# A change to a kernel

A Trainium2 kernel in raw Bass. Each change is traced through the code before it is run; then its result is given, and at the end why.

## The inputs

The reference program's inputs, by name, type and shape:

~~~text
x: float32 [3125, 256]
src: int32 [50000]
dst: int32 [50000]
edge_type_16: int32 [50000]
edge_weight1: float32 [50000, 1]
L0_gnn_w1: float32 [16, 128, 2, 2]
L0_gnn_loop_w1: float32 [256, 256]
L0_gnn_b1: float32 [256]
L0_gnn_w2: float32 [16, 128, 2, 2]
L0_gnn_loop_w2: float32 [256, 256]
L0_gnn_b2: float32 [256]
L0_ffn_Wr: float32 [256, 8]
L0_ffn_br: float32 [8]
L0_ffn_W1: float32 [8, 256, 256]
L0_ffn_b1: float32 [8, 256]
L0_ffn_g1: float32 [8, 256]
L0_ffn_be1: float32 [8, 256]
L0_ffn_m1: float32 [8, 256]
L0_ffn_v1: float32 [8, 256]
L0_ffn_W2: float32 [8, 256, 256]
L0_ffn_b2: float32 [8, 256]
L0_ffn_g2: float32 [8, 256]
L0_ffn_be2: float32 [8, 256]
L0_ffn_m2: float32 [8, 256]
L0_ffn_v2: float32 [8, 256]
L0_ffn_Wo: float32 [8, 256, 256]
L0_ffn_bo: float32 [8, 256]
L1_gnn_W1: float32 [256, 256]
L1_gnn_b1: float32 [256]
L1_gnn_W2: float32 [256, 256]
L1_gnn_att_src: float32 [256]
L1_gnn_att_dst: float32 [256]
L1_gnn_b2: float32 [256]
L1_ffn_Wr: float32 [256, 8]
L1_ffn_br: float32 [8]
L1_ffn_W1: float32 [8, 256, 512]
L1_ffn_b1: float32 [8, 512]
L1_ffn_W2: float32 [8, 512, 256]
L1_ffn_b2: float32 [8, 256]
L1_ffn_gamma: float32 [256]
L1_ffn_beta: float32 [256]
L2_gnn_W_self: float32 [256, 256]
L2_gnn_W_neigh: float32 [256, 256]
L2_ffn_Wg: float32 [256, 8]
L2_ffn_bg: float32 [8]
L2_ffn_W1: float32 [8, 256, 1024]
L2_ffn_b1: float32 [8, 1024]
L2_ffn_W2: float32 [8, 1024, 256]
L2_ffn_b2: float32 [8, 256]
L3_gnn_W1: float32 [256, 256]
L3_gnn_a1_src: float32 [4, 64]
L3_gnn_a1_dst: float32 [4, 64]
L3_gnn_b1: float32 [256]
L3_gnn_ln_g: float32 [256]
L3_gnn_ln_b: float32 [256]
L3_gnn_W2: float32 [256, 256]
L3_gnn_a2_src: float32 [1, 256]
L3_gnn_a2_dst: float32 [1, 256]
L3_gnn_b2: float32 [256]
L3_ffn_attention_mask: float32 [8, 1, 1, 256]
L3_ffn_wr: float32 [256, 1]
L3_ffn_br: float32 [1]
L3_ffn_w1: float32 [256, 1024]
L3_ffn_b1: float32 [1024]
L3_ffn_w2: float32 [1024, 256]
L3_ffn_b2: float32 [256]
~~~

## The kernel

This version passes the check below. Parts that the changes do not touch are left out, as marked.

~~~python
from contextlib import ExitStack
import numpy as np
import concourse.bass as bass
from concourse import mybir
ALU = mybir.AluOpType
ACT = mybir.ActivationFunctionType
AX = mybir.AxisListType.X
F32 = mybir.dt.float32
BF16 = mybir.dt.bfloat16
I32 = mybir.dt.int32
U32 = mybir.dt.uint32
P = 128
D = 256
DC = D // P
N = 3125
NPT = 125
NT = N // NPT
NPAD = NT * P
E = 50000
# ... lines 20 to 29 stand in the diff
BIG = float(2 ** 100)
MAXK = 32
# ... lines 32 to 38 stand in the diff
    def __call__(self, ins):
        ins.then_inc(self.sem, 1)
        self.n += 1
        self.eng.wait_ge(self.sem, self.n)
def hold(eng, sem, count):
    eng.wait_ge(sem, count)
    eng.sem_inc(Net.passed[eng.engine], 1)
def start(eng, *sems):
    for sem in sems:
        eng.sem_inc(sem, 1)
def ahead(eng, sem, count):
    hold(eng, sem, count + 1)
class LoopChain:
    def __init__(self, eng, sem, i, per):
        self.eng, self.sem, self.i, self.per, self.n = eng, sem, i, per, 0
    def __call__(self, ins):
        ins.then_inc(self.sem, 1)
        self.n += 1
        hold(self.eng, self.sem, self.i * self.per + self.n)
    def all(self, steps):
# ... lines 59 to 61 left out
        hold(self.eng, self.sem, self.i * self.per + self.n)
    def end(self):
# ... lines 64 to 73 left out
            def _(sp):
                for sem in self.sems:
                    sp.sem_clear(sem)
    def sb(self, name, shape, dt=F32):
        return self.ctx.enter_context(self.nc.sbuf_tensor(f"{self.tag}_{name}", shape, dt))
    def sem(self, name):
        self.sems.append(self.ctx.enter_context(self.nc.semaphore(f"{self.tag}_{name}")))
        return self.sems[-1]
# ... lines 82 to 87 left out
def floor125(chain, v, q, tmp, qi, x):
    chain(v.tensor_scalar(qi, x, -62.0, 1.0 / NPT, ALU.add, ALU.mult))
    chain(v.tensor_copy(q, qi))
    chain(v.scalar_tensor_tensor(out=tmp, in0=q, scalar=-float(NPT), in1=x, op0=ALU.mult, op1=ALU.add))
    chain(v.scalar_tensor_tensor(out=q, in0=tmp, scalar=float(NPT), in1=q, op0=ALU.is_ge, op1=ALU.add))
    chain(v.tensor_scalar(tmp, tmp, 0.0, -1.0, ALU.is_lt, ALU.mult))
    chain(v.tensor_tensor(q, q, tmp, ALU.add))
def setup(K):
    nc = K.nc
    with Phase(nc, "setup") as ph:
        loaded, iota_done, consts = ph.sem("loaded"), ph.sem("iota_done"), ph.sem("consts")
        zeroed = ph.sem("zeroed")
        irow = ph.sb("irow", [P, P], I32)
        icol = ph.sb("icol", [P, 1], I32)
        block = ph.block()
        @block.gpsimd
        def _(pool):
            pool.iota(irow[:, :], [[1, P]], base=0, channel_multiplier=0).then_inc(iota_done, 1)
            pool.iota(icol[:, :], [[0, 1]], base=0, channel_multiplier=1).then_inc(iota_done, 1)
        @block.vector
        def _(dve):
            dve.memset(K.x[:, :, :], 0.0).then_inc(zeroed, 1)
            dve.wait_ge(iota_done, 2)
            dve.tensor_copy(K.col_f[:, :], icol[:, :]).then_inc(consts, 1)
            dve.tensor_copy(K.row_f[:, :], irow[:, :]).then_inc(consts, 1)
            dve.tensor_copy(K.row_b[:, :], irow[:, :]).then_inc(consts, 1)
            dve.memset(K.ones[:, :], 1.0).then_inc(consts, 1)
            dve.wait_ge(consts, 4)
            dve.tensor_scalar(K.ident[:, :], K.row_f[:, :], K.col_f[:, 0:1], None, ALU.is_equal).then_inc(consts, 1)
            dve.tensor_scalar(K.ident_b[:, :], K.row_f[:, :], K.col_f[:, 0:1], None, ALU.is_equal).then_inc(consts, 1)
            dve.tensor_scalar(K.before[:, :], K.row_f[:, :], K.col_f[:, 0:1], None, ALU.is_gt).then_inc(consts, 1)
        @block.sync
        def _(sp):
            x_rows = K.inp["x"].rearrange("(t p) d -> p t d", p=NPT)
            sp.wait_ge(zeroed, 1)
            sp.dma_start(K.x[0:112, :, :], x_rows[0:112]).then_inc(loaded, 16)
            sp.dma_start(K.x[112:NPT, :, :], x_rows[112:NPT]).then_inc(loaded, 16)
            sp.wait_ge(loaded, 32)
def sort_edges(K, rec, addr):
    nc = K.nc
    with Phase(nc, "sort") as ph:
        loaded, filled, defaults = ph.sem("loaded"), ph.sem("filled"), ph.sem("defaults")
        step, sums, iota_done = ph.sem("step"), ph.sem("sums"), ph.sem("iota_done")
# ... lines 131 to 133 left out
        dst, src, bkt, rank, tmp, tmp2, one = (
# ... lines 135 to 138 left out
        tiles, ends, offs = ph.sb("tiles", [P, NT]), ph.sb("ends", [P, NT]), ph.sb("offs", [P, NT])
        tiles_i = ph.sb("tiles_i", [P, NT], I32)
# ... lines 141 to 144 left out
        block = ph.block()
        tail = E - (P - 1) * EC
        ps_tot = K.ps[:, 0, 0:NT]
# ... lines 148 to 162 left out
        def _(pool):
            pool.iota(kt_i[:, :], [[1, KT]], base=0, channel_multiplier=0).then_inc(iota_done, 1)
            pool.iota(ecol_i[:, :], [[1, EC]], base=0, channel_multiplier=0).then_inc(iota_done, 1)
            pool.iota(bnum_i[:, :], [[1, NT]], base=0, channel_multiplier=0).then_inc(iota_done, 1)
        @block.tensor
        def _(pe):
            pe.wait_ge(placed, 1)
            pe.matmul(ps_tot, K.ones[:, :], rowtot[:, 0, :], start=True, stop=True).then_inc(sums, 1)
            pe.matmul(ps_before, K.before[:, :], rowtot[:, 0, :], start=True, stop=True).then_inc(sums, 1)
        @block.vector
        def _(dve):
# ... lines 174 to 194 left out
            link(dve.scalar_tensor_tensor(out=rec[:, :, 0], in0=rec[:, :, 1], scalar=float(R), in1=tmp[:, :],
                                          op0=ALU.mult, op1=ALU.add))
            link(dve.scalar_tensor_tensor(out=rec[:, :, 2], in0=bkt[:, :], scalar=-float(NPT), in1=dst[:, :],
                                          op0=ALU.mult, op1=ALU.add))
            link(dve.tensor_copy(rec[:, :, 3], w[:, :]))
            with dve.Fori(0, NT // UN) as i:
# ... lines 201 to 203 left out
                turn.all([dve.tensor_tensor_scan(scan[:, u, :], one[:, :], mine[:, u, :], 0.0, ALU.mult, ALU.add)
                          for u in range(UN)])
                turn.all([dve.tensor_copy(rowtot[:, 0, bass.ds(i * UN, UN)], scan[:, :, EC - 1])]
                         + [dve.tensor_tensor(mine[:, u, :], mine[:, u, :], scan[:, u, :], ALU.mult) for u in range(UN)])
                for u in range(UN):
                    turn(dve.tensor_tensor(rank[:, :], rank[:, :], mine[:, u, :], ALU.add))
# ... lines 210 to 218 stand in the diff
            link(dve.tensor_tensor(offs[:, :], offs[:, :], ps_before, ALU.add))
            with dve.Fori(0, NT // UN) as i:
                turn = LoopChain(dve, lstep2, i, 2 * UN)
# ... lines 222 to 225 left out
                turn.end()
            link(dve.tensor_copy(ti[:, :], rank[:, :]))
            link(dve.tensor_scalar(ti[:, :], ti[:, :], 7, None, ALU.logical_shift_right))
            link(dve.tensor_copy(tmp[:, :], ti[:, :]))
            link(dve.scalar_tensor_tensor(out=rank[:, :], in0=tmp[:, :], scalar=-float(P), in1=rank[:, :],
                                          op0=ALU.mult, op1=ALU.add))
            link(dve.scalar_tensor_tensor(out=rank[:, :], in0=rank[:, :], scalar=float(KT), in1=tmp[:, :],
                                          op0=ALU.mult, op1=ALU.add))
            link(dve.tensor_scalar(ecol[:, :], ecol[:, :], float(KT * P), None, ALU.add))
            link(dve.scalar_tensor_tensor(out=tmp[:, :], in0=bkt[:, :], scalar=float(NT), in1=ecol[:, :],
# ... lines 236 to 239 left out
            with dve.Fori(0, NT - 1) as b:
                hold(dve, step, link.n + b)
                dve.scalar_tensor_tensor(out=dt[:, :], in0=kt[:, :], scalar=ends[:, bass.ds(b, 1)], in1=dt[:, :],
# ... lines 243 to 248 stand in the diff
        step, turned, copied, stored = (ph.sem(n) for n in ("step", "turned", "copied", "stored"))
        loaded, taken = ph.sem("loaded"), ph.sem("taken")
        s_last, s_last_t, s_last_of, s_counted = (ph.sem(n) for n in ("last", "last_t", "last_of", "counted"))
        rec_sb = ph.sb("rec_sb", [P, KT, 4])
        last = ph.sb("last", [NT, KT], BF16)
        whole, src_p = ph.sb("whole", [P, KT], I32), ph.sb("src_p", [P, KT])
        out = ph.sb("out", [CB, 2, 4, P], BF16)
        block = ph.block()
# ... lines 257 to 286 left out
        def _(pe):
            pe.wait_ge(taken, 4)
            pe.wait_ge(step, 4)
            for i, rows in enumerate((src_p, K.slot_dst)):
                for c in range(4):
                    pe.transpose(K.ps[0:CB, i * 4 + c, 0:P], rows[:, c * CB:(c + 1) * CB], K.ident[:, :]).then_inc(turned, 1)
# ... lines 293 to 302 left out
        def _(sp):
            slots = K.rec_dram[0:KT * P, :].rearrange("(p k) c -> p k c", p=P)
            sp.dma_start(rec_sb[:, :, :], slots).then_inc(loaded, 16)
            sp.wait_ge(copied, 8)
            for i in range(2):
                sp.dma_start(K.pair_rows[i].rearrange("(c k) e -> k c e", k=CB), out[:, i, :, :]).then_inc(stored, 16)
            sp.wait_ge(stored, 32)
# ... lines 310 to 312 left out
def relation_tables(K, tag, w_name, loop_name, pre, pre_steps, norm, scatter=None):
    nc = K.nc
    with Phase(nc, tag) as ph:
        loaded, prep, dchain = ph.sem("loaded"), ph.sem("prep"), ph.sem("dchain")
        s_pre, s_tr, s_xt, s_mm = ph.sem("pre"), ph.sem("tr"), ph.sem("xt"), ph.sem("mm")
# ... lines 318 to 327 left out
        s_var, s_rstd, s_free = ph.sem("var"), ph.sem("rstd"), ph.sem("free")
        if scatter is not None:
            scattered = ph.by_rows("scattered", 2)
        block = ph.block()
# ... lines 332 to 336 left out
        def _(sp):
# ... lines 338 to 344 left out
            with sp.Fori(0, NT // UN) as it:
# ... lines 346 to 352 left out
                sp.sem_inc(s_free, 1)
# ... lines 354 to 399 left out
        def _(act):
            start(act, s_xt, ev_act)
            with act.Fori(0, NT // UN) as it:
# ... lines 403 to 405 left out
                for u in range(UN):
# ... lines 407 to 410 left out
                    act.copy(xt[:, u, :, :], ps_t[u % 2].rearrange("p (c f) -> p c f", c=DC)).then_inc(s_xt, 1)
# ... lines 412 to 421 left out
            def _(pool):
                for j in range(EC):
                    pool.indirect_dma_start(K.rec_dram, bass.IndirectOffsetOnAxis(addr[:, j:j + 1], 0),
                                            rec[:, j, :], None).then_inc(scattered[j % 2], 16)
        @block.tensor
        def _(pe):
# ... lines 428 to 430 left out
            with pe.Fori(0, NT // UN) as it:
                for u in range(UN):
# ... lines 433 to 439 left out
                    for q in range(NQ - 1):
# ... lines 441 to 445 left out
                        pe.matmul(K.ps[:, banks[q % 4], :], xt[:, u, c, :],
                                  diag[:, c, rg * 4:rg * 4 + 4, :].rearrange("p r f -> p (r f)"),
                                  start=True, stop=True).then_inc(s_mm, 1)
                    for c in range(DC):
                        mm = pe.matmul(K.ps[:, 6, 0:D], xt[:, u, c, :], w_loop[:, c, :], start=c == 0, stop=c == DC - 1)
                    mm.then_inc(s_mm, 1)
# ... lines 452 to 492 stand in the diff
            if heads > 1:
                hold(dve, gathered[b], (it + 1) * (16 * G))
            for u in range(G):
                k = g * G + u
                dst = K.slot_dst[:, bass.ds(k, 1)]
                if weights is None or heads > 1:
                    ins = dve.tensor_scalar(hot[:, b, u, :], K.row_f[:, :], dst, None, ALU.is_equal)
                else:
                    w = weights[:, bass.ds(k, 1), 0] if heads else weights[:, bass.ds(k, 1)]
                    ins = dve.tensor_scalar(hot[:, b, u, :], K.row_f[:, :], dst, w, ALU.is_equal, ALU.mult)
                ins.then_inc(s_hot, 1)
                if heads > 1:
                    wide = weights[:, bass.ds(k, 1), :].rearrange("p a h -> p (a h)").unsqueeze(2).to_broadcast([P, heads, W // heads])
                    dve.tensor_tensor(heads_of(msg[:, b, u, :], heads), heads_of(rows_in[:, b, u, :], heads), wide,
# ... lines 507 to 568 stand in the diff
    nc = K.nc
    wide = D * len(w_names) if w_names and not gate_cols else gate_cols
    with Phase(nc, tag) as ph:
        loaded, s_stored = ph.sem("loaded"), ph.sem("stored")
        dchain, bchain, s_var, s_rstd = ph.sem("dchain"), ph.sem("bchain"), ph.sem("var"), ph.sem("rstd")
        s_pre, s_tr, s_xt, s_mm = ph.sem("pre"), ph.sem("tr"), ph.sem("xt"), ph.sem("mm")
# ... lines 575 to 581 left out
        tools.vec, tools.mv, tools.ph, tools.xin = vec, mv, ph, xin
# ... lines 583 to 586 left out
        block = ph.block()
# ... lines 588 to 593 left out
        def _(sp):
# ... lines 595 to 603 left out
            if table is not None:
                rows, ready = table
# ... lines 606 to 660 left out
        def _(act):
            start(act, s_xt, s_apost)
            def front(it):
# ... lines 664 to 666 left out
                for u in range(UN):
# ... lines 668 to 675 left out
                    act.copy(to, ps_t[u % 2].rearrange("p (c f) -> p c f", c=DC)).then_inc(s_xt, 1)
# ... lines 677 to 689 left out
        if copy_xt or keep_xn:
            @block.gpsimd
            def _(pool):
                start(pool, s_kept)
                with pool.Fori(0, NT // UN) as it:
                    for u in range(UN):
                        t = it * UN + u
                        if keep_xn:
                            hold(pool, s_pre, t + 1)
                            pool.tensor_copy(K.aux[:, t, :], xin[:, u, :]).then_inc(s_kept, 1)
# ... lines 700 to 703 left out
        def _(pe):
# ... lines 705 to 707 left out
            with pe.Fori(0, NT // UN) as it:
# ... lines 709 to 715 left out
                for u in range(UN if products else 0):
# ... lines 717 to 726 left out
                    mm.then_inc(s_mm, 1)
# ... lines 728 to 744 left out
def dense_experts(K, tag):
    nc = K.nc
    NE = 8
    CH = UN * P
    HF = CH // 2
    with Phase(nc, tag) as ph:
        consts, prep, turned = ph.sem("consts"), ph.sem("prep"), ph.sem("turned")
        w_in = [ph.sem("w_in0"), ph.sem("w_in1")]
        s_one, s_h1, s_two, s_h2, s_out, s_add = (ph.sem(n) for n in ("one", "h1", "two", "h2", "out", "add"))
# ... lines 754 to 761 left out
        block = ph.block()
# ... lines 763 to 770 left out
        def _(sp):
            for i, n in enumerate(order):
                rows = K.inp[f"L0_ffn_{n}"].rearrange("e (c p) -> (e c) p", p=P)
# ... lines 774 to 884 left out
        tiles = bass.ds(it * UN, UN)
# ... lines 886 to 892 left out
def edge_weights(K, tag, heads, self_tiles):
# ... lines 894 to 896 left out
    GE = 20
    NE = KT // GE
    QB = 4
    BK = GE // QB * H
    SB = 4 if H > 1 else GE
    assert NE % 2 == 0 and SB * NT * H <= 512
    with Phase(nc, tag) as ph:
        step, lchain, split = ph.sem("step"), ph.sem("lchain"), ph.sem("split")
        s_hot, s_away, s_raw, s_sel, s_e, s_top, s_red = (
            ph.sem(n) for n in ("hot", "away", "raw", "sel", "e", "top", "red"))
# ... lines 907 to 911 left out
        rows_in, rows_again = [ph.sem(f"rows_in{b}") for b in range(2)], [ph.sem(f"rows_again{b}") for b in range(2)]
# ... lines 913 to 930 left out
        block = ph.block()
        score_src, score_dst = K.score_src[:, :, 0:H], K.score_dst[:, :, 0:H]
# ... lines 933 to 935 left out
        NM = len(ps_max)
        parts = GE // SB
# ... lines 938 to 975 left out
        link = Chain(nc.vector, step)
# ... lines 977 to 1025 left out
        def _(dve):
# ... lines 1027 to 1048 left out
            def sources(chain, it, k):
                tiles = K.src_tile[:, bass.ds((it * 2 + k) * GE, GE)].unsqueeze(2).to_broadcast([P, GE, NT])
# ... lines 1051 to 1143 left out
        def _(pe):
            pe.sem_inc(s_raw, 2)
            pe.sem_inc(s_top, 2 * BK)
            pe.sem_inc(s_back, 2)
# ... lines 1148 to 1161 left out
            def by_rows(it, k, first, end):
# ... lines 1163 to 1166 left out
                for q in range(first, end):
                    j, h = q // H, q % H
                    bank = ps_max[(q + b * BK) % NM]
                    hold(pe, s_red, g * BK + q + 1)
                    pe.matmul(bank, K.ident_b[:, :], away[:, b, j * QB * P:(j + 1) * QB * P], start=True, stop=False,
                              skip_group_check=True)
# ... lines 1173 to 1206 left out
def finish_attention(K, tag, heads, bias_name, relu=False, to_aux=False):
    nc = K.nc
    f = D // heads
    with Phase(nc, tag) as ph:
        loaded, step = ph.sem("loaded"), ph.sem("step")
        bias, total = ph.sb("bias", [P, D]), ph.sb("total", [P, NT, heads])
        block = ph.block()
        @block.sync
        def _(sp):
            sp.dma_start(bias[:, :], K.inp[bias_name].partition_broadcast(P)).then_inc(loaded, 16)
        @block.vector
# ... lines 1218 to 1227 stand in the diff
                dve.scalar_tensor_tensor(out=K.x[:, :, :], in0=K.aux[:, :, :], scalar=0.0, in1=K.x[:, :, :],
                                         op0=ALU.max, op1=ALU.add)
            elif not to_aux:
                dve.tensor_tensor(K.x[:, :, :], K.x[:, :, :], K.aux[:, :, :], ALU.add)
def add_mean(K, tag):
    nc = K.nc
    with Phase(nc, tag) as ph:
        step = ph.sem("step")
        weight = ph.sb("weight", [P, NT])
        block = ph.block()
        @block.vector
        def _(dve):
            link = Chain(dve, step)
            sums = K.acc[:, :, 0:D]
            link(dve.tensor_scalar(weight[:, :], K.degree[:, :], 1.0, None, ALU.max))
            link(dve.reciprocal(weight[:, :], weight[:, :]))
            link(dve.tensor_tensor(sums, sums, weight[:, :].unsqueeze(2).to_broadcast([P, NT, D]), ALU.mult))
            dve.tensor_tensor(K.x[:, :, :], K.x[:, :, :], sums, ALU.add)
def degree_roots(K):
    with Phase(K.nc, "dinv") as ph:
        a, b = ph.sem("a"), ph.sem("b")
        block = ph.block()
        @block.vector
        def _(dve):
            dve.tensor_scalar(K.dinv[:, :], K.degree[:, :], 1.0, None, ALU.add).then_inc(a, 1)
            dve.wait_ge(b, 1)
            dve.reciprocal(K.dinv[:, :], K.dinv[:, :]).then_inc(a, 1)
        @block.scalar
        def _(act):
            act.wait_ge(a, 1)
            act.sqrt(K.dinv[:, :], K.dinv[:, :]).then_inc(b, 1)
# ... lines 1259 to 1263 left out
        block = ph.block()
        @block.sync
        def _(sp):
            sp.dma_start(bias[:, :], K.inp[bias_name].partition_broadcast(P)).then_inc(loaded, 16)
        @block.vector
        def _(dve):
            link = Chain(dve, step)
            link(dve.tensor_tensor(K.x[:, :, :], K.x[:, :, :], K.acc[:, :, 0:D], ALU.add))
            link(dve.tensor_tensor(K.x[:, :, :], K.x[:, :, :], K.loop_out[:, :, :], ALU.add))
            dve.wait_ge(loaded, 16)
            link(dve.tensor_tensor(K.x[:, :, :], K.x[:, :, :], bias[:, :].unsqueeze(1).to_broadcast([P, NT, D]), ALU.add))
def wide_experts(K, tag, turns, pairs, HC, act, load, target, beside=None):
# ... lines 1276 to 1279 left out
    with Phase(nc, tag) as ph:
        w_in = [ph.sem(f"w_in{b}") for b in range(pairs)]
        s_one, s_h, s_out, s_bias, s_add, s_index = (ph.sem(n) for n in ("one", "h", "out", "bias", "add", "index"))
# ... lines 1283 to 1288 left out
        block = ph.block()
# ... lines 1290 to 1292 left out
        def _(sp):
            with sp.Fori(0, turns) as eo:
                for b in range(pairs):
                    ahead(sp, s_add, eo * (pairs * NT))
                    with nc.allow_non_contiguous_dma(reason="biases by partitions"):
                        load(sp, eo, b, w1[:, b, :, :], w2[:, b, :, :], b1[:, b, :], b2[:, b, :], w_in[b])
# ... lines 1299 to 1337 left out
        def _(pe):
            start(pe, s_out)
            with pe.Fori(0, turns) as eo:
                for b in range(pairs):
                    hold(pe, w_in[b], (eo + 1) * 64)
                    with pe.Fori(0, NCH) as ch:
                        n = ((eo * pairs + b) * NCH + ch) * (HC * 2)
                        m = (eo * pairs + b) * NT + ch * UN
                        for hc in range(HC):
                            for half in range(2):
# ... lines 1348 to 1353 left out
                                mm.then_inc(s_one, 1)
                        hold(pe, s_h, n + HC * 2)
                        for u in range(UN):
# ... lines 1357 to 1360 left out
                            mm.then_inc(s_out, 1)
def route_tokens(K, tag):
    nc = K.nc
    NE = 8
    NS = NB_X * TB
    with Phase(nc, tag) as ph:
        step, counted, zeroed, scan = ph.sem("step"), ph.sem("counted"), ph.sem("zeroed"), ph.sem("scan")
        s_mask, s_slots, s_ring, filled, iota_done = (ph.sem(n) for n in ("mask", "slots", "ring", "filled", "iota_done"))
        moved = ph.by_rows("moved", 1)[0]
        ZC = 8
        zero = ph.sb("zero", [P, NS * D // P // ZC])
        real, pad = ph.sb("real", [P, 1]), ph.sb("pad", [P, 1])
        one = ph.sb("one", [P, NT])
        mask, tot, incl, slot, tmp = (ph.sb(n, [P, NT, NE]) for n in ("mask", "tot", "incl", "slot", "tmp"))
        blocks_i, blocks, ends, first = ph.sb("blocks_i", [P, NE], I32), *(ph.sb(n, [P, NE]) for n in ("blocks", "ends", "first"))
        s12, to = ph.sb("s12", [P, 2, NT]), ph.sb("to", [P, 2, NT])
# ... lines 1377 to 1380 left out
        block = ph.block()
        flat = lambda a: a[:, :, :].rearrange("p t e -> p (t e)")
        ps_before, ps_tot = K.ps[:, 0, 0:NT * NE], K.ps[:, 1, 0:NT * NE]
        @block.sync
        def _(sp):
            sp.wait_ge(filled, 1)
            cells = K.sorted_x[0:NS, :].rearrange("(p r) d -> p (r d)", p=P).rearrange("p (k c) -> p k c", k=ZC)
            for i in range(ZC):
                sp.dma_start(cells[:, i, :], zero[:, :]).then_inc(zeroed, 16)
            sp.wait_ge(zeroed, ZC * 16)
        @block.tensor
        def _(pe):
            pe.wait_ge(s_mask, 1)
            pe.matmul(ps_before, K.before[:, :], flat(mask), start=True, stop=True).then_inc(counted, 1)
            pe.matmul(ps_tot, K.ones[:, :], flat(mask), start=True, stop=True).then_inc(counted, 1)
        @block.vector
        def _(dve):
            link = Chain(dve, step)
            dve.memset(zero[:, :], 0.0).then_inc(filled, 1)
# ... lines 1400 to 1464 left out
def sorted_experts(K, tag, load, act, HC):
    nc = K.nc
    QT = TB // P
    with Phase(nc, tag) as ph:
        w_in = [ph.sem(f"w_in{b}") for b in range(2)]
        s_tr, s_xt, s_one, s_h, s_out, s_y, s_free = (ph.sem(n) for n in ("tr", "xt", "one", "h", "out", "y", "free"))
# ... lines 1471 to 1475 left out
        block = ph.block()
# ... lines 1477 to 1479 left out
        rows = K.sorted_x[0:NB_X * TB, :].rearrange("(n q p) d -> n p q d", q=QT, p=P)
        out_rows = K.sorted_y.rearrange("(n q p) d -> n p q d", q=QT, p=P)
        @block.sync
        def _(sp):
            with sp.Fori(0, NB_X // 2) as it:
                for b in range(2):
                    n = it * 2 + b
                    e = nc.values_load(K.block_expert[0:1, bass.ds(n, 1)], engines=[sp.engine], min_val=0, max_val=7,
                                       skip_runtime_bounds_check_because="it counts 7 comparisons")
                    hold(sp, s_out, (n + 1) * QT)
                    hold(sp, s_y, (n + 1) * QT)
                    with nc.allow_non_contiguous_dma(reason="biases by partitions"):
                        load(sp, e, w1[:, b, :, :], w2[:, b, :, :], b1[:, b, :], b2[:, b, :], w_in[b])
                    sp.dma_start(xs[:, b, :, :], rows[bass.ds(n, 1)].rearrange("a p q d -> p (a q) d")).then_inc(w_in[b], 16)
# ... lines 1494 to 1534 left out
        def _(dve):
            dve.sem_inc(s_y, 2 * QT)
            with dve.Fori(0, NB_X // 2) as it:
                for b in range(2):
                    n = it * 2 + b
                    hold(dve, w_in[b], (it + 1) * 80)
                    hold(dve, s_free, n + 1)
                    for q in range(QT):
                        hold(dve, s_out, n * QT + q + 1 + 2 * QT)
                        dve.tensor_tensor(y[:, b, q, :], ps_out[q], b2[:, b, :], ALU.add).then_inc(s_y, 1)
        @block.gpsimd
        def _(pool):
            pool.sem_inc(s_free, 2)
            with pool.Fori(0, NB_X // 2) as it:
                for b in range(2):
                    n = it * 2 + b
                    hold(pool, s_y, (n + 1) * QT + 2 * QT)
                    pool.dma_start(out_rows[bass.ds(n, 1)].rearrange("a p q d -> p (a q) d"), y[:, b, :, :]).then_inc(stored, 16)
                    hold(pool, stored, (n + 1) * 16)
                    pool.sem_inc(s_free, 1)
def combine_experts(K, tag):
    nc = K.nc
    PARTS = 5
    with Phase(nc, tag) as ph:
        s_ring, s_add, lchain = ph.sem("ring"), ph.sem("add"), ph.sem("lchain")
        gathered = ph.by_rows("gathered", PARTS)
        ring_idx = ph.sb("ring_idx", [P, PARTS, 2], I32)
        rows_in = ph.sb("rows_in", [P, PARTS, 2, D])
        block = ph.block()
        @block.gpsimd
        def _(pool):
            with pool.Fori(0, NT // PARTS) as it:
                for b in range(PARTS):
                    t = it * PARTS + b
                    hold(pool, s_add, t + 1)
                    pool.tensor_copy(ring_idx[:, b, :], K.slots[:, :, t]).then_inc(s_ring, 1)
                    hold(pool, s_ring, t + 1)
                    for i in range(2):
                        pool.indirect_dma_start(rows_in[:, b, i, :], None, K.sorted_y,
                                                bass.IndirectOffsetOnAxis(ring_idx[:, b, i:i + 1], 0)).then_inc(gathered[b], 16)
# ... lines 1575 to 1590 left out
def route_two(K, tag):
    nc = K.nc
    NE, CAP = 8, float(-(-N * 5 // (4 * 8)))
    with Phase(nc, tag) as ph:
        loaded, step, s_logits, s_in, s_exp = (ph.sem(n) for n in ("loaded", "step", "logits", "in", "exp"))
        wr, br = ph.sb("wr", [P, DC, NE]), ph.sb("br", [P, NE])
        total = ph.sb("total", [P, DC])
        p, el, best = ph.sb("p", [P, NE]), ph.sb("el", [P, NE]), ph.sb("best", [P, 8])
        one, pair, index = ph.sb("one", [P, 1]), ph.sb("pair", [P, 2]), ph.sb("index", [P, 8], U32)
        s_total = ph.sem("total")
        block = ph.block()
        @block.sync
        def _(sp):
            sp.dma_start(wr[:, :, :], K.inp["L1_ffn_Wr"].rearrange("(c p) e -> p c e", p=P)).then_inc(loaded, 16)
            sp.dma_start(br[:, :], K.inp["L1_ffn_br"].partition_broadcast(P)).then_inc(loaded, 16)
        @block.tensor
        def _(pe):
            pe.wait_ge(loaded, 32)
            pe.wait_ge(s_total, 1)
            for c in range(DC):
                mm = pe.matmul(K.ps[:, 0, 0:NE], total[:, c:c + 1].to_broadcast([P, P]), wr[:, c, :], start=c == 0, stop=c == DC - 1)
            mm.then_inc(s_logits, 1)
        @block.scalar
        def _(sc):
            for i, a in enumerate((p[:, :], p[:, :], pair[:, 1:2])):
                sc.wait_ge(s_in, i + 1)
                sc.activation(a, a, ACT.Exp).then_inc(s_exp, 1)
# ... lines 1618 to 1646 left out
def add_normed(K, tag, gamma_name, beta_name):
    nc = K.nc
    with Phase(nc, tag) as ph:
# ... lines 1650 to 1652 left out
        block = ph.block()
        @block.sync
        def _(sp):
            sp.dma_start(gamma[:, :], K.inp[gamma_name].partition_broadcast(P)).then_inc(loaded, 16)
            sp.dma_start(beta[:, :], K.inp[beta_name].partition_broadcast(P)).then_inc(loaded, 16)
        @block.scalar
        def _(sc):
            with sc.Fori(0, NT // UN) as it:
                hold(sc, s_var, it + 1)
                sc.sqrt(mv[:, :, 1], mv[:, :, 1]).then_inc(s_rstd, 1)
        @block.vector
        def _(dve):
            dve.wait_ge(loaded, 32)
            with dve.Fori(0, NT // UN) as it:
# ... lines 1667 to 1671 left out
                rows = K.aux[:, bass.ds(it * UN, UN), :]
# ... lines 1673 to 1700 left out
def rank_rows(K, tag):
    nc = K.nc
    with Phase(nc, tag) as ph:
        step, s_row, s_copied, s_diag = (ph.sem(n) for n in ("step", "row", "copied", "diag"))
        diag = ph.sb("diag", [P, NT, NPT])
        block = ph.block()
# ... lines 1707 to 1709 left out
        def _(pe):
            pe.wait_ge(s_diag, 1)
            for i, (a, b) in enumerate(cuts):
                pe.matmul(K.ps[:, i, 0:b - a], K.ones[:, :], flat_diag[:, a:b], start=True, stop=True).then_inc(s_row, 1)
        @block.scalar
        def _(sc):
            for i, (a, b) in enumerate(cuts):
                sc.wait_ge(s_row, i + 1)
                sc.copy(flat[:, a:b], K.ps[:, i, 0:b - a]).then_inc(s_copied, 1)
        @block.vector
        def _(dve):
            link = Chain(dve, step)
            wide = [P, NT, NPT]
            eye = K.ident[:, 0:NPT].unsqueeze(1).to_broadcast(wide)
            dve.tensor_tensor(diag[:, :, :], eye, K.token_w[:, :].unsqueeze(2).to_broadcast(wide), ALU.mult).then_inc(s_diag, 1)
            link(dve.memset(K.earlier[:, 0:N], 1.0))
            link(dve.memset(K.earlier[:, N:2 * N], 0.0))
            link(dve.tensor_scalar(K.earlier[:, N:N + NPT], K.row_f[:, 0:NPT], K.col_f[:, 0:1], None, ALU.is_lt))
            dve.wait_ge(s_copied, len(cuts))
            link(dve.tensor_tensor(diag[:, :, :], flat.rearrange("p (t n) -> p t n", n=NPT), eye, ALU.mult))
            link(dve.tensor_reduce(K.own_value[:, :], diag[:, :, :], AX, ALU.add))
# ... lines 1731 to 1743 left out
        block = ph.block()
        @block.vector
        def _(dve):
            link = Chain(dve, step)
            y = K.acc[:, :, 0:D]
            link(dve.scalar_tensor_tensor(out=gate[:, :], in0=K.rank[:, :], scalar=float(count), in1=K.token_w[:, :],
                                          op0=ALU.is_lt, op1=ALU.mult))
            link(dve.tensor_tensor(y, y, gate[:, :].unsqueeze(2).to_broadcast([P, NT, D]), ALU.mult))
            link(dve.tensor_tensor(K.x[:, :, :], K.x[:, :, :], K.aux[:, :, :], ALU.add))
            dve.tensor_tensor(K.x[:, :, :], K.x[:, :, :], y, ALU.add)
def add_normed(K, tag, gamma_name, beta_name):
    nc = K.nc
    with Phase(nc, tag) as ph:
# ... lines 1757 to 1759 left out
        block = ph.block()
        @block.sync
        def _(sp):
            sp.dma_start(gamma[:, :], K.inp[gamma_name].partition_broadcast(P)).then_inc(loaded, 16)
            sp.dma_start(beta[:, :], K.inp[beta_name].partition_broadcast(P)).then_inc(loaded, 16)
        @block.scalar
        def _(sc):
            with sc.Fori(0, NT // UN) as it:
                hold(sc, s_var, it + 1)
                sc.sqrt(mv[:, :, 1], mv[:, :, 1]).then_inc(s_rstd, 1)
        @block.vector
        def _(dve):
            dve.wait_ge(loaded, 32)
            with dve.Fori(0, NT // UN) as it:
# ... lines 1774 to 1778 left out
                rows = K.aux[:, bass.ds(it * UN, UN), :]
# ... lines 1780 to 1807 left out
def largest_gates(K, tag, count):
    nc = K.nc
    with Phase(nc, tag) as ph:
        step, lchain, s_row, s_copied, s_diag = (ph.sem(n) for n in ("step", "lchain", "row", "copied", "diag"))
        diag, rows = ph.sb("diag", [P, NT, NPT]), ph.sb("rows", [P, NT, NPT])
        earlier = ph.sb("earlier", [P, 2 * N])
        found, value, rank = ph.sb("found", [P, N]), ph.sb("value", [P, NT]), ph.sb("rank", [P, NT])
        block = ph.block()
# ... lines 1816 to 1818 left out
        def _(pe):
            pe.wait_ge(s_diag, 1)
            for i, (a, b) in enumerate(cuts):
                pe.matmul(K.ps[:, i, 0:b - a], K.ones[:, :], flat_diag[:, a:b], start=True, stop=True).then_inc(s_row, 1)
        @block.scalar
        def _(sc):
            for i, (a, b) in enumerate(cuts):
                sc.wait_ge(s_row, i + 1)
                sc.copy(flat[:, a:b], K.ps[:, i, 0:b - a]).then_inc(s_copied, 1)
# ... lines 1828 to 1851 left out
def store(K, out):
    nc = K.nc
    with Phase(nc, "store") as ph:
        stored = ph.sem("stored")
        block = ph.block()
        @block.sync
        def _(sp):
            rows = out.rearrange("(t p) d -> p t d", p=NPT)
            sp.dma_start(rows[0:112], K.x[0:112, :, :]).then_inc(stored, 16)
            sp.dma_start(rows[112:NPT], K.x[112:NPT, :, :]).then_inc(stored, 16)
            sp.wait_ge(stored, 32)
def build(nc, inp, out):
    K = Net()
    K.nc, K.inp = nc, inp
    ctx = ExitStack()
    with ctx:
        def sb(name, shape, dt=F32):
            return ctx.enter_context(nc.sbuf_tensor(name, shape, dt))
        Net.ctx = ctx
        Net.passed = {e.engine: ctx.enter_context(nc.semaphore(f"passed_{name}")) for name, e in (
            ("sp", nc.sync), ("act", nc.scalar), ("pe", nc.tensor), ("dve", nc.vector), ("pool", nc.gpsimd))}
        K.ps = ctx.enter_context(nc.psum_tensor("ps", [P, 8, 512], F32))
        K.x = sb("x_nodes", [P, NT, D])
        K.acc = sb("acc", [P, NT, TW])
        K.loop_out = K.aux = sb("aux", [P, NT, D])
        K.row_f, K.row_b = sb("row_f", [P, P]), sb("row_b", [P, P], BF16)
        K.col_f = sb("col_f", [P, 1])
        K.ident, K.ident_b = sb("ident", [P, P]), sb("ident_b", [P, P], BF16)
        K.before, K.ones = sb("before", [P, P]), sb("ones", [P, P])
# ... lines 1881 to 1886 stand in the diff
        K.att_table = nc.dram_tensor("att_table", [NPAD, TW], F32).ap()
        K.dinv = sb("dinv", [P, NT])
        K.pair_rows = nc.dram_tensor("pair_rows", [2, KT, P], BF16).ap()
# ... lines 1890 to 1893 left out
        def pre_hidden(dve, turn, t, u, xin, mv, bias):
            turn(dve.tensor_tensor(xin, K.acc[:, t, 0:D], bias[:, :], ALU.add))
            turn(dve.tensor_tensor(xin, xin, K.loop_out[:, t, :], ALU.add))
            return dve.tensor_scalar(xin, xin, 0.0, None, ALU.max)
        with ExitStack() as scope:
            rec = scope.enter_context(nc.sbuf_tensor("rec", [P, EC, 4], F32))
            addr = scope.enter_context(nc.sbuf_tensor("addr", [P, EC], I32))
            sort_edges(K, rec, addr)
            relation_tables(K, "rel1", "L0_gnn_w1", "L0_gnn_loop_w1", pre_norm, 2 * UN + 1, True, scatter=(rec, addr))
        K.src_tile, K.tile_f = sb("src_tile", [P, KT]), sb("tile_f", [P, KT])
        K.in_tile = sb("in_tile", [NT, KT], BF16)
        K.last_of = sb("last_of", [CB, 4, NT])
        K.no_edge = sb("no_edge", [P, NT])
# ... lines 1907 to 1911 left out
        K.xt = sb("xt_nodes", [P, DC, NPAD])
        K.gate = sb("gate", [P, NT, 8])
# ... lines 1914 to 1916 left out
        K.edge_w = sb("edge_w", [P, KT, 4])
        K.score_src, K.score_dst = sb("score_src", [P, NT, 4]), sb("score_dst", [P, NT, 4])
# ... lines 1919 to 1925 left out
        node_pass(K, "gcn", ["L1_gnn_W1"], [], normed(K), 0, norm=lambda t: K.x[:, t, :], post=scaled,
                  table=(K.node_table, aux_rows))
        edge_sum(K, "sum3", K.node_table, K.src_row, None)
        def gcn_out(dve, turn, it, xin, tools):
            tiles, wide = bass.ds(it * UN, UN), [P, UN, D]
# ... lines 1931 to 1941 left out
        K.pick = sb("pick", [P, 2], I32)
        node_pass(K, "prep1", [], [], normed(K), 0, norm=lambda t: K.x[:, t, :], keep_xt=True, keep_xn=True)
        route_two(K, "route1")
        def load_picked(sp, eo, b, w1, w2, b1, b2, sem):
            e = nc.values_load(K.pick[0:1, b:b + 1], engines=[sp.engine], min_val=0, max_val=7)
            one = bass.ds(e, 1)
            sp.dma_start(w1, K.inp["L1_ffn_W1"][one, :, :].rearrange("a (c p) n -> p (a c) n", p=P)).then_inc(sem, 16)
            sp.dma_start(w2, K.inp["L1_ffn_W2"][one, :, :].rearrange("a (c p) n -> p (a c) n", p=P)).then_inc(sem, 16)
            sp.dma_start(b1, K.inp["L1_ffn_b1"][one, :].rearrange("a (c p) -> p (a c)", p=P)).then_inc(sem, 16)
            sp.dma_start(b2, K.inp["L1_ffn_b2"][one, :].to_broadcast([P, D])).then_inc(sem, 16)
        wide_experts(K, "ffn1", 1, 2, 4, ACT.Gelu, load_picked, K.aux)
        add_normed(K, "res1b", "L1_ffn_gamma", "L1_ffn_beta")
        def max_k(dve, turn, it, ps, tools):
            tiles = bass.ds(it * UN, UN)
# ... lines 1956 to 1967 left out
        K.slots, K.slot_gate = sb("slots", [P, 2, NT], I32), sb("slot_gate", [P, 2, NT])
        K.block_expert = sb("block_expert", [P, NB_X], I32)
        K.sorted_x = nc.dram_tensor("sorted_x", [NB_X * TB + 2 * NPAD, D], F32).ap()
        K.sorted_y = nc.dram_tensor("sorted_y", [NB_X * TB, D], F32).ap()
        def load_expert(sp, e, w1, w2, b1, b2, sem):
            one = bass.ds(e, 1)
            sp.dma_start(w1, K.inp["L2_ffn_W1"][one, :, :].rearrange("a (c p) n -> p (a c) n", p=P)).then_inc(sem, 16)
            sp.dma_start(w2, K.inp["L2_ffn_W2"][one, :, :].rearrange("a (c p) n -> p (a c) n", p=P)).then_inc(sem, 16)
            sp.dma_start(b1, K.inp["L2_ffn_b1"][one, :].rearrange("a (c p) -> p (a c)", p=P)).then_inc(sem, 16)
            sp.dma_start(b2, K.inp["L2_ffn_b2"][one, :].to_broadcast([P, D])).then_inc(sem, 16)
# ... lines 1978 to 1991 left out
        def mid_norm(dve, turn, it, xin, tools):
            tiles, wide = bass.ds(it * UN, UN), [P, UN, D]
# ... lines 1994 to 1999 left out
        node_pass(K, "gat3", ["L3_gnn_W2"], [(f"L3_gnn_{v}", D) for v in ("ln_g", "ln_b", "a2_src", "a2_dst")],
                  mid_norm, 4, norm=lambda t: K.aux[:, t, :], post=post, post_steps=n, act_post=act_post,
                  table=(K.att_table, acc_rows), ones_cols=ones_of(K, 1))
# ... lines 2003 to 2005 left out
        K.token_w = sb("token_w", [P, NT])
# ... lines 2007 to 2026 left out
def kernel(**inputs):
# ... lines 2028 to 2033 left out
    for name, value in inputs.items():
# ... lines 2035 to 2038 left out
        inp[name] = nc.dram_tensor(f"in_{name}", list(a.shape), _mybir.dt.from_np(a.dtype), kind="ExternalInput").ap()
# ... lines 2040 to 2043 left out
~~~

## The check

Each version is built for the chip and then run in the instruction-level simulator with its race detector on. The run must end, and the outputs must be finite and agree with the reference within bounds. A version can fail by a data race, a semaphore race, a deadlock, NaN or inf, wrong values, a read of memory that it has not written, or a refusal by the build. The simulator fills memory that was never written with NaN and refuses most reads of bytes that still belong to an earlier tile.

## Change 1, to the kernel above

~~~diff
--- before.py
+++ after.py
@@ -20,10 +20,9 @@
 EC = 392
 R = 16
 G = 4
-PAIR = 2
 KT = 440
+KS = 420
 CB = KT // 4
-NG = KT // G
 RING = 5
 UN = 5
 TW = D + 4
@@ -32,7 +31,7 @@
 TB = 256
 NB_X = 32
 LN_EPS = 1e-5
-assert (E + NT * (PAIR * P - 1)) // (PAIR * P) * PAIR <= KT and NG % RING == 0 and NT % UN == 0
+assert (E + NT * (P - 1)) // P <= KS <= KT and KS % (RING * G) == 0 and NT % UN == 0
 class Chain:
     def __init__(self, eng, sem):
         self.eng, self.sem, self.n = eng, sem, 0
@@ -210,9 +209,9 @@
                 turn.end()
             dve.sem_inc(placed, 1)
             dve.wait_ge(sums, 2)
-            link(dve.tensor_scalar(tiles_i[:, :], ps_tot, float(PAIR * P - 1), None, ALU.add))
-            link(dve.tensor_scalar(tiles_i[:, :], tiles_i[:, :], 8, None, ALU.logical_shift_right))
-            link(dve.tensor_scalar(tiles[:, :], tiles_i[:, :], float(PAIR), None, ALU.mult))
+            link(dve.tensor_scalar(tiles_i[:, :], ps_tot, float(P - 1), None, ALU.add))
+            link(dve.tensor_scalar(tiles_i[:, :], tiles_i[:, :], 7, None, ALU.logical_shift_right))
+            link(dve.tensor_copy(tiles[:, :], tiles_i[:, :]))
             link(dve.tensor_tensor_scan(ends[:, :], one[:, 0:NT], tiles[:, :], 0.0, ALU.mult, ALU.add))
             link(dve.tensor_tensor(offs[:, :], ends[:, :], tiles[:, :], ALU.subtract))
             link(dve.tensor_scalar(offs[:, :], offs[:, :], float(P), -1.0, ALU.mult, ALU.add))
@@ -243,6 +242,8 @@
                                          op0=ALU.is_ge, op1=ALU.add).then_inc(step, 1)
             dve.wait_ge(step, link.n + NT - 1)
             dve.tensor_copy(K.tile_of[:, :], dt[:, :])
+            dve.tensor_copy(K.tile_end[:, 0:NT - 1], ends[:, 0:NT - 1])
+            dve.memset(K.tile_end[:, NT - 1:NT], KS)
 def edge_rows(K):
     nc = K.nc
     with Phase(nc, "edge_rows") as ph:
@@ -452,41 +453,35 @@
 def edge_sum(K, tag, table, rows, weights, count=False, heads=0):
     nc = K.nc
     SLOTS = RING * G
-    GP = G // PAIR
-    BANKS = RING
-    W = heads * (D // heads + 1) if heads else D
+    f = D // heads if heads else D
+    W = heads * (f + 1) if heads else D
     TCOLS = TW if heads else D
     with Phase(nc, tag) as ph:
-        zeroed, s_idx, s_hot, s_mm, s_acc = (ph.sem(n) for n in ("zeroed", "idx", "hot", "mm", "acc"))
-        s_one, s_deg = ph.sem("one"), ph.sem("deg")
+        s_zeroed, s_hot, s_mm, s_free = (ph.sem(n) for n in ("zeroed", "hot", "mm", "free"))
+        s_one, s_out = ph.sem("one"), ph.sem("out")
         gathered = ph.by_rows("gathered", RING)
-        ring_idx = ph.sb("ring_idx", [P, RING, G], I32)
         rows_in = ph.sb("rows_in", [P, RING, G, TCOLS])
         hot = ph.sb("hot", [P, RING, G, P])
         hot_b, one_b = ph.sb("hot_b", [P, RING, G, P], BF16), ph.sb("one_b", [P, 1], BF16)
         msg = ph.sb("msg", [P, RING, G, W]) if heads > 1 else rows_in
+        zero = ph.sb("zero", [P, W])
         block = ph.block()
         per = 2 if count or heads > 1 else 1
-        @block.scalar
-        def _(act):
-            with act.Fori(0, NG // RING) as it:
-                for b in range(RING):
-                    g = it * RING + b
-                    hold(act, s_mm, (g + 1) * G)
-                    act.copy(ring_idx[:, b, :], rows[:, bass.ds(g * G, G)]).then_inc(s_idx, 1)
+        outs = 2 if count or heads else 1
+        def sums(side):
+            return K.ps[:, side, 0:W]
+        def counts(side):
+            return K.ps[:, 2 + side, 0:1]
         @block.gpsimd
         def _(pool):
-            if count:
-                pool.memset(one_b[:, :], 1.0).then_inc(s_one, 1)
-            with pool.Fori(0, NG // RING) as it:
-                for b in range(RING):
-                    g = it * RING + b
-                    hold(pool, s_idx, g + 1)
-                    hold(pool, s_mm, (g + 1) * G)
-                    for u in range(G):
-                        pool.indirect_dma_start(rows_in[:, b, u, :], None, table,
-                                                bass.IndirectOffsetOnAxis(ring_idx[:, b, u:u + 1], 0)
-                                                ).then_inc(gathered[b], 16)
+            for g in range(KS // G):
+                b = g % RING
+                if g >= RING:
+                    pool.wait_ge(s_mm, (g + 1) * G)
+                for u in range(G):
+                    k = g * G + u
+                    pool.indirect_dma_start(rows_in[:, b, u, :], None, table,
+                                            bass.IndirectOffsetOnAxis(rows[:, k:k + 1], 0)).then_inc(gathered[b], 16)
         def one_hot(dve, it, b):
             g = it * RING + b
             hold(dve, s_mm, (g + 1) * G)
@@ -507,62 +502,55 @@
                                       ALU.mult).then_inc(s_hot, 1)
                 if count:
                     dve.tensor_scalar(hot_b[:, b, u, :], K.row_b[:, :], dst, None, ALU.is_equal).then_inc(s_hot, 1)
-        def add(dve, it, b):
-            g = it * RING + b
-            for q in range(GP):
-                n = g * GP + q
-                bank = (b * GP + q) % BANKS
-                tile = nc.values_load(K.tile_of[0:1, bass.ds(g * G + q * PAIR, 1)], engines=[dve.engine], min_val=0,
-                                      max_val=NT - 1, skip_runtime_bounds_check_because="it counts NT - 1 comparisons")
-                hold(dve, s_mm, n * PAIR + PAIR + SLOTS)
-                hold(dve, s_acc, n + BANKS)
-                dve.tensor_tensor(K.acc[:, tile, 0:W], K.acc[:, tile, 0:W], K.ps[:, bank, 0:W], ALU.add).then_inc(s_acc, 1)
+        @block.vector
+        def _(dve):
+            dve.memset(zero[:, :], 0.0).then_inc(s_one, 1)
+            dve.memset(one_b[:, :], 1.0).then_inc(s_one, 1)
+            with dve.Fori(0, KS // SLOTS) as it:
+                for b in range(RING):
+                    one_hot(dve, it, b)
+        @block.scalar
+        def _(act):
+            act.wait_ge(s_one, 2)
+            for side in range(2):
+                act.copy(sums(side), zero[:, :]).then_inc(s_zeroed, 1)
+                act.copy(counts(side), zero[:, 0:1]).then_inc(s_zeroed, 1)
+            for t in range(NT):
+                end = nc.values_load(K.tile_end[0:1, t:t + 1], engines=[act.engine], min_val=0, max_val=KS,
+                                     skip_runtime_bounds_check_because="it counts at most KS edge tiles")
+                hold(act, s_mm, end + SLOTS)
+                if heads:
+                    parts = sums(t % 2).rearrange("p (h f) -> p h f", h=heads)
+                    act.copy(K.aux[:, t, :].rearrange("p (h f) -> p h f", h=heads), parts[:, :, 0:f]).then_inc(s_out, 1)
+                    act.copy(K.score_dst[:, t, 0:heads], parts[:, :, f]).then_inc(s_out, 1)
+                else:
+                    act.copy(K.acc[:, t, 0:D], sums(t % 2)).then_inc(s_out, 1)
                 if count:
-                    hold(dve, s_deg, n + BANKS)
-                    dve.tensor_tensor(K.degree[:, bass.ds(tile, 1)], K.degree[:, bass.ds(tile, 1)],
-                                      K.ps[:, bank, D:D + 1], ALU.add).then_inc(s_deg, 1)
-        @block.vector
-        def _(dve):
-            dve.sem_inc(s_acc, BANKS)
-            dve.sem_inc(s_deg, BANKS)
-            if not heads:
-                dve.memset(K.acc[:, :, :], 0.0).then_inc(zeroed, 1)
+                    act.copy(K.degree[:, t:t + 1], counts(t % 2)).then_inc(s_out, 1)
+                act.wait_ge(s_out, (t + 1) * outs)
                 if count:
-                    dve.memset(K.degree[:, :], 0.0).then_inc(zeroed, 1)
-                dve.wait_ge(zeroed, 2 if count else 1)
-            with dve.Fori(0, NG // RING) as it:
-                ahead = 2 if heads > 1 else RING
-                for b in range(RING + ahead):
-                    if b < RING:
-                        one_hot(dve, it, b)
-                    if b >= ahead:
-                        add(dve, it, b - ahead)
+                    act.copy(counts(t % 2), zero[:, 0:1])
+                act.copy(sums(t % 2), zero[:, :]).then_inc(s_free, 1)
         @block.tensor
         def _(pe):
             pe.sem_inc(s_mm, SLOTS)
-            if count:
-                pe.wait_ge(s_one, 1)
-            with pe.Fori(0, NG // RING) as it:
+            pe.sem_inc(s_free, 2)
+            pe.wait_ge(s_zeroed, 4)
+            with pe.Fori(0, KS // SLOTS) as it:
                 for b in range(RING):
-                    g = it * RING + b
                     hold(pe, gathered[b], (it + 1) * (16 * G))
-                    hold(pe, s_hot, (g + 1) * (G * per))
-                    for q in range(GP):
-                        n = g * GP + q
-                        bank = (b * GP + q) % BANKS
-                        hold(pe, s_acc, n + 1)
+                    for u in range(G):
+                        k = it * SLOTS + b * G + u
+                        tile = nc.values_load(K.tile_of[0:1, bass.ds(k, 1)], engines=[pe.engine], min_val=0, max_val=NT - 1,
+                                              skip_runtime_bounds_check_because="it counts NT - 1 comparisons")
+                        side = tile % 2
+                        hold(pe, s_hot, (k + 1) * per)
+                        hold(pe, s_free, tile + 1)
                         if count:
-                            hold(pe, s_deg, n + 1)
-                        for i in range(PAIR):
-                            u = q * PAIR + i
-                            mm = pe.matmul(K.ps[:, bank, 0:W], hot[:, b, u, :], msg[:, b, u, 0:W],
-                                           start=i == 0, stop=i == PAIR - 1)
-                            if not count:
-                                mm.then_inc(s_mm, 1)
-                        for i in range(PAIR if count else 0):
-                            u = q * PAIR + i
-                            pe.matmul(K.ps[:, bank, D:D + 1], hot_b[:, b, u, :], one_b[:, :], start=i == 0,
-                                      stop=i == PAIR - 1, skip_group_check=True).then_inc(s_mm, 1)
+                            pe.matmul(K.ps[:, bass.ds(side + 2, 1), 0:1].rearrange("p a n -> p (a n)"), hot_b[:, b, u, :], one_b[:, :],
+                                      start=False, stop=True, skip_group_check=True)
+                        pe.matmul(K.ps[:, bass.ds(side, 1), 0:W].rearrange("p a n -> p (a n)"), hot[:, b, u, :], msg[:, b, u, 0:W],
+                                  start=False, stop=True, skip_group_check=True).then_inc(s_mm, 1)
 def node_pass(K, tag, w_names, vectors, pre, pre_steps, norm=None, post=None, post_steps=0, act_post=None,
               table=None, keep_xt=False, keep_xn=False, batch_post=None, batch_steps=0, gate_cols=0, gates_exp=True,
               ones_cols=None):
@@ -1218,10 +1206,12 @@
         def _(dve):
             link = Chain(dve, step)
             rows = K.acc[:, :, 0:heads * (f + 1)].rearrange("p t (h f) -> p t h f", h=heads)
-            link(dve.tensor_scalar(total[:, :, :], rows[:, :, :, f], 0.5, None, ALU.max))
+            sums = K.aux[:, :, :].rearrange("p t (h f) -> p t h f", h=heads)
+            link(dve.tensor_tensor(total[:, :, :], rows[:, :, :, f], K.score_dst[:, :, 0:heads], ALU.add))
+            link(dve.tensor_scalar(total[:, :, :], total[:, :, :], 0.5, None, ALU.max))
             link(dve.reciprocal(total[:, :, :], total[:, :, :]))
-            link(dve.tensor_tensor(K.aux[:, :, :].rearrange("p t (h f) -> p t h f", h=heads), rows[:, :, :, 0:f],
-                                   total[:, :, :].unsqueeze(3).to_broadcast([P, NT, heads, f]), ALU.mult))
+            link(dve.tensor_tensor(sums, sums, rows[:, :, :, 0:f], ALU.add))
+            link(dve.tensor_tensor(sums, sums, total[:, :, :].unsqueeze(3).to_broadcast([P, NT, heads, f]), ALU.mult))
             dve.wait_ge(loaded, 16)
             link(dve.tensor_tensor(K.aux[:, :, :], K.aux[:, :, :], bias[:, :].unsqueeze(1).to_broadcast([P, NT, D]), ALU.add))
             if relu:
@@ -1881,6 +1871,7 @@
         K.tile_of, K.rel_row, K.src_row = (sb(n, [P, KT], I32) for n in ("tile_of", "rel_row", "src_row"))
         K.slot_dst, K.slot_w = sb("slot_dst", [P, KT]), sb("slot_w", [P, KT])
         K.degree = sb("degree", [P, NT])
+        K.tile_end = sb("tile_end", [P, NT], I32)
         K.rec_dram = nc.dram_tensor("rec_dram", [KT * P + EC, 4], F32).ap()
         K.rel_table = nc.dram_tensor("rel_table", [NPAD, R, D], F32).ap()
         K.node_table = nc.dram_tensor("node_table", [NPAD, D], F32).ap()
~~~

### Trace

1. Hunks in order.
   - Constants: PAIR and NG go. KS=420 is added and the assert is rewritten.
   - sort_edges: tiles per bucket become (count+127)>>7. `K.tile_end` is written after `K.tile_of`.
   - edge_sum head: new `zero` [P,W], semaphores s_zeroed, s_free and s_out, PSUM banks 0-1 (sums) and 2-3 (counts). `ring_idx` and its ACT loop are removed, and gathers are unrolled on pool reading `rows[:, k:k+1]`.
   - edge_sum body: DVE adds are removed, ACT evacuates per node tile, and PE accumulates into a bank chosen at run time.
   - finish_attention: acc is added to aux, and score_dst to the totals.
   - build: `K.tile_end` [P,NT] I32.

2. Does KS suffice? (50000+25*127)//128 = 53175//128 = 415 <= 420 <= 440, and 420 % 20 = 0, so 21 trips of 20 slots. `tile_of` counts `ends[b] <= k` over b = 0..23, so tile t owns slots ends[t-1]..ends[t]-1 and slots past the last edge go to tile 24. `tile_end[24]` is 420, which matches the last slot PE handles, 419. Slots 420..439 are never gathered, and the assert line bars edges from them.

3. Sorting. A count of 2000 gives 2127>>7 = 16 tiles. `offs` becomes (ends - tiles)*128 - 1, from the retained lines, so a bucket starts on a tile boundary. `tile_end[:, 0:24]` is a float-to-int copy of `ends`, whose scan was linked and which no printed line rewrites. The memset covers column 24 only, so the two writes are disjoint. They end the phase, as the `tile_of` copy does. The Phase exit is left out, so what drains there cannot be read.

4. Gather. For g = 0..4 there is no wait and the slots are fresh. g=5 waits `s_mm >= 24`, that is 20 from `pe.sem_inc(s_mm, SLOTS)` plus matmuls 0..3, the readers of slot row 0 where `msg` is `rows_in`. The middle g=52 (b=2) waits 212, meaning matmuls 0..191, so group 47 is done. The last g=104 waits 420, so matmuls 0..399 and group 99 are done. PE waits `gathered[b] >= (it+1)*64`, the full total of four DMAs. No fifth can add early, since the next four wait on the matmuls that follow this wait. The Trainium skill's DMA page warns that two in-flight DMAs sharing a semaphore can fill each other's count; here only the full sum is awaited, which needs all four. The offsets come straight from a [P,1] column of `rows`, the form the printed scatter uses with `addr`.

5. Hot and msg. `one_hot` holds `s_mm >= (g+1)*G` before overwriting row b, the same count as the gather. With per=2 and count, each u increments for hot, then hot_b. PE's `s_hot >= (k+1)*2` therefore covers both. With heads>1 it covers hot and msg. With heads==1 msg is rows_in and the weight sits in hot. At k=419 PE waits 840, which equals 420*2.

6. Start values. DVE increments s_one twice (zero, one_b). ACT waits 2, writes banks 0,2,1,3 and increments s_zeroed to 4. PE waits 4, so both PSUM zeros and one_b precede its first matmul.

7. Is accumulation with `start=False` everywhere sound? The Trainium skill's PSUM page says ScalarE writes neither set nor clear the written bits, and that zero is the only seed safe either way: a set bit adds to 0, a clear bit overwrites and sets. The first matmul of a tile is right in both states, and later ones find the bit set. No start=True is issued in banks 0-3 in this phase, so no bits are cleared mid-sum. W is at most 4*65 = 260 columns, inside a bank, and counts live in separate banks.

8. Bank hand-over. s_free starts at 2. Tile 0 needs 1, tile 1 needs 2, and tile 2 needs 3, which means ACT freed tile 0. ACT for tile 0 waits `s_mm >= ends[0]+20`: with ends[0]=16, that is 36, all tile-0 matmuls. Meanwhile PE may write tile 1 in banks 1 and 3 while ACT touches 0 and 2. PE blocks at the first slot of tile 2 until ACT's zeroing increments s_free. At tile 24 PE needs s_free 25, meaning tiles 0..22 freed. ACT for tile 23 waits `end_23`, which PE passes before tile 24, and for tile 24 it waits 440, which PE reaches at slot 419. No cycle.

9. Can the unsignalled counts be read early? The count matmul carries no increment; the following sums matmul does. The skill's PSUM page says matmuls start and complete in program order, so s_mm covers it. On ACT, `act.copy(counts(t % 2), zero[:, 0:1])` carries no increment; the sums zeroing after it does. ACT is stated to be strict FIFO. Whether the detector takes that as completion order is not shown; the copy is one column followed by one of 256. A residual doubt stays here.

10. ACT against itself: reads increment s_out (outs = 2 for count or heads, else 1), and `act.wait_ge(s_out, (t + 1) * outs)` precedes zeroing. The next read of that bank, at t+2, comes after s_mm proves tile t+2's matmuls ran, and those waited on s_free. An empty bucket would skip this chain, but 50000 edges over 25 buckets make one unlikely.

11. Is s_free a mixed semaphore? PE adds 2, ACT adds 1 each. ACT's first needs s_mm above 20, so a matmul issued after PE's increment. Ordered, unless tile 0 were empty.

12. Destinations. Without heads, `acc[:, t, 0:D]` is written whole for 25 tiles, replacing memset plus add; printed readers take 0:D. Columns 256..259 lose their memset, but the attention table's writers (`ones_cols`, post) are left out. Degree is written for every t. With heads, aux and `score_dst[:, t, 0:heads]` are written before finish_attention reads them. The old finish overwrote aux without reading it, so aux held nothing needed there. Dividing sum by total after the addition equals the old acc path.

13. Operands and space. The destination is a run-time PSUM bank via `bass.ds(side, 1)` from `tile % 2`. The skill bars more than one bank per matmul. Whether the builder accepts the modulo, and 25 loads on ACT plus 20 per PE body in registers, is not printed. Growth per partition is at most about 1040+100 bytes less 80 for `ring_idx`. The total cannot be formed. Leftover uses of PAIR or NG in unseen lines cannot be excluded; none is printed.

14. Weighing: nothing certain was found. The riskiest access is ACT's zeroing of banks that PE refills, closed by `hold(pe, s_free, tile + 1)` with ACT's s_mm and s_out waits. Lesser doubts are the unsignalled counts zeroing and builder acceptance of the run-time bank. The forecast is a pass.

Verdict before the run: it passes the check (chance of passing: 70 in 100).

### Result

The version read memory that it had not written, or went out of bounds.

~~~text
RuntimeError: Attempt to read data for sbuf tensor acc (id: 7) accessed memory that's partially uninitialized
~~~

## Trying a fix

Step 12 found this. The message's `acc` (id 7) has TW = 260 columns; without heads only 256 are now written, so 256..259 stay partially uninitialized. The reader is likely the left-out attention table store. Repair: clear `D:TW` where the removed memset stood.

~~~diff
--- before.py
+++ after.py
@@ -507,4 +507,6 @@
             dve.memset(zero[:, :], 0.0).then_inc(s_one, 1)
             dve.memset(one_b[:, :], 1.0).then_inc(s_one, 1)
+            if not heads:
+                dve.memset(K.acc[:, :, D:TW], 0.0).then_inc(s_one, 1)
             with dve.Fori(0, KS // SLOTS) as it:
                 for b in range(RING):
@@ -512,5 +514,5 @@
         @block.scalar
         def _(act):
-            act.wait_ge(s_one, 2)
+            act.wait_ge(s_one, 2 if heads else 3)
             for side in range(2):
                 act.copy(sums(side), zero[:, :]).then_inc(s_zeroed, 1)
~~~

Every pass without heads again defines all 260 columns: ACT writes 0..255, DVE clears 256..259. ACT waits for three increments there and two with heads, so the clear precedes every ACT write to `acc`, and no space is added. The passes with heads keep what `acc` holds. The main risk is a second fault hidden behind this read, in the attention sums written to `aux` and `score_dst`, which the failed run may not have reached. Chance of passing: 77 in 100.

The patched version ran through, but was refused by a rule of the check.

~~~text
loaded_wait: it waits on a semaphore against a value that is loaded from memory and that nothing bounds; a chip waits for ever on a negative one: load it with value_load(min_val=, max_val=), which asserts them, or wait against max(value, 0): ['Activation_tmp_11766', 'Activation_tmp_11776', 'Activation_tmp_11786', 'Activation_tmp_11796', 'Activation_tmp_11806', 'Activation_tmp_11816', 'Activation_tmp_11826', 'Activation_tmp_11836', 'Activa
~~~

### A second try, on top of the first

The first fault is gone: the patched version ran through, and a rule that its stop had hidden now refuses it. The names `Activation_tmp_11766` onward, where the list is cut, belong to ACT. ACT loads `end` from `K.tile_end` and then waits in `hold(act, s_mm, end + SLOTS)`. The load names 0 and KS, but `skip_runtime_bounds_check_because` drops the check that would assert them, so nothing bounds the wait's count. The change brought in that load and wait. PE has the same slip: `tile` is loaded with the check skipped and used in `hold(pe, s_free, tile + 1)`; whether the cut part lists it cannot be seen. The repair can let both loads assert their bounds, as the load in `load_picked` does. Removing the two skip arguments keeps the waits and every count.

~~~diff
--- before.py
+++ after.py
@@ -519,6 +519,5 @@
                 act.copy(counts(side), zero[:, 0:1]).then_inc(s_zeroed, 1)
             for t in range(NT):
-                end = nc.values_load(K.tile_end[0:1, t:t + 1], engines=[act.engine], min_val=0, max_val=KS,
-                                     skip_runtime_bounds_check_because="it counts at most KS edge tiles")
+                end = nc.values_load(K.tile_end[0:1, t:t + 1], engines=[act.engine], min_val=0, max_val=KS)
                 hold(act, s_mm, end + SLOTS)
                 if heads:
@@ -544,6 +543,5 @@
                     for u in range(G):
                         k = it * SLOTS + b * G + u
-                        tile = nc.values_load(K.tile_of[0:1, bass.ds(k, 1)], engines=[pe.engine], min_val=0, max_val=NT - 1,
-                                              skip_runtime_bounds_check_because="it counts NT - 1 comparisons")
+                        tile = nc.values_load(K.tile_of[0:1, bass.ds(k, 1)], engines=[pe.engine], min_val=0, max_val=NT - 1)
                         side = tile % 2
                         hold(pe, s_hot, (k + 1) * per)
~~~

Both loaded counts become asserted: `end` within 0 to 420 and `tile` within 0 to 24, which the values written by `sort_edges` meet. The previous run ended with no other complaint, and no wait or increment moves. The risks are the added checks themselves: 20 in PE's loop body and 25 on ACT per pass may need registers or instructions that the build refuses, and the rule may not follow the bound through the added constant. Chance of passing: 75 in 100.

The patched version passed the check.

The run confirms both patches together: `acc` is defined wherever it is read, and the loaded waits satisfy the rule. No run tested the PE hunk alone, so its need is not proven, and the patched version was not run on a chip. The attention table store remains a guess at left-out lines. The first patch defines the four columns; its third `s_one` count also orders columns that ACT never writes. The second asserts the bounds that the rule asks for; the stored counts are in range either way, so it mends no hang that these values would cause.

## Why change 1 failed

The first rule, no read of memory never written, is the checker's. Before the change every `edge_sum` without heads cleared `acc` at full width, so later uses of TW columns were safe.

The second rule is also the checker's: a count that a wait takes from memory needs asserted bounds or a wait against `max(value, 0)`, since a negative one leaves a chip waiting for ever. Before the change `edge_sum` loaded `tile` with the check skipped too, but used it only to index `acc` and `degree`; its waits counted with constants and loop variables. The stored values are in range by the code's own counting, yet the skip leaves that unasserted.

On a chip: not run. If the row is one-head, PE reads `msg[:, b, u, 0:W]`, 257 columns, so stale 257..259 would be copied and never used. Without the reader, harm cannot be settled.

The trace in hindsight. Step 12 did not find the fault, though the first try says so; it met the place and let it go: "Columns 256..259 lose their memset, but the attention table's writers (`ones_cols`, post) are left out." It left open whether those writers cover all four columns, and step 14 then did not weigh the matter.

Printed lines gave the warning. `att_table` is TW wide, `rows_in` gathers `TCOLS` = TW with heads, and the "gat3" pass is declared with `ones_of(K, 1)`, while W for one head is 257. Step 12's remark "printed readers take 0:D" speaks only of the sums without heads; `finish_attention` takes `0:heads * (f + 1)`, which is 257 columns for one head and 260 for four.

Step 13 counted the loads on ACT and PE as a matter of registers. It did not ask what bounds them now that `end` and `tile` feed waits, although both loads skip their bounds check in the diff.

The patched version keeps the unsignalled counts zeroing of step 9 and the run-time bank of step 13, and the check accepted both.

To carry over. When a whole-buffer memset is replaced by writes of a narrower slice, list the columns no longer written and look for every use of the full width, including tables declared as wide as the buffer; a remainder that some use reads before any write is a fault, and one whose readers are not printed is an open doubt. When a loaded value becomes the count of a wait, see that its bounds are asserted or that the wait takes `max(value, 0)`.
